# A change to a kernel

A Trainium2 kernel in Tile for eight cores. Each change is traced through the code before it is run; then its result is given, and at the end why.

## The inputs

From the reference program:

~~~python
kernel_name = 'mk_decoder_postln_d1_seqx_r8_ddc8bf'
~~~

The reference program's inputs, by name, type and shape, before any split over the cores:

~~~text
x: bfloat16 [4, 512, 128]
ctx_1024: bfloat16 [4, 77, 128]
L0_attn_W_qkv: bfloat16 [384, 128]
L0_attn_W_o: bfloat16 [128, 128]
L0_xattn_Wq: bfloat16 [128, 128]
L0_xattn_bq: bfloat16 [128]
L0_xattn_Wk: bfloat16 [128, 128]
L0_xattn_bk: bfloat16 [128]
L0_xattn_Wv: bfloat16 [128, 128]
L0_xattn_bv: bfloat16 [128]
L0_xattn_Wo: bfloat16 [128, 128]
L0_xattn_bo: bfloat16 [128]
L0_ffn_Wg: bfloat16 [128, 8]
L0_ffn_W1: bfloat16 [8, 128, 512]
L0_ffn_b1: bfloat16 [8, 512]
L0_ffn_W2: bfloat16 [8, 512, 128]
L0_ffn_b2: bfloat16 [8, 128]
~~~

## The kernel

This version passes the check below. Lines that stand in the diff are not repeated here, as marked.

~~~python
import contextlib
import numpy as np
import concourse.bass as bass
from concourse import mybir
BF = mybir.dt.bfloat16
F32 = mybir.dt.float32
I32 = mybir.dt.int32
ACTF = mybir.ActivationFunctionType
# ... lines 9 to 14 stand in the diff
EPS = 1e-5
BLKS = ((0, 3), (1, 2))
GROUP = [list(range(8))]
def input_shard_spec():
    return {
        "x": (("core_a", "core_b"), None, None),
        "ctx_1024": (("core_a", "core_b"), None, None),
    }
def _tables():
    import ml_dtypes
    slopes = np.array([(2.0 ** -0.5) ** (i + 1) for i in range(H)])
    pos = np.arange(128)
    tab = np.zeros((128, 3 * 128 + 4 * 32))
    tab[:, 0:128] = np.eye(128)
    tab[:, 128:256] = np.eye(128) - 1.0 / 128
    tab[:, 256:384] = pos[:, None] <= pos[None, :]
    for kb in range(4):
        blk = np.ones((128, H, 2))
        blk[:, :, 0] = np.exp(-slopes[None, :] * (kb * 128 + pos)[:, None])
        tab[:, 384 + kb * 32:416 + kb * 32] = blk.reshape(128, 32)
    tabf = np.zeros((128, 128 + 8))
    tabf[:, 0:128] = np.eye(128)
    for j in range(4):
        tabf[:, 128 + j] = ((pos % 32) // 8 == j) * HD ** -0.5
    for row in range(16):
        r, j = row // 2, row % 2
        tabf[row, 132] = 4 * (r // 2) + BLKS[r % 2][j]
    return np.ascontiguousarray(tab).astype(ml_dtypes.bfloat16), tabf.astype(np.float32)
def kernel(tc, ins, outs):
    nc = tc.nc
    out = outs[0]
    tab_np, tabf_np = _tables()
    tab_d = nc.inline_tensor(tab_np, name="tab")
    tabf_d = nc.inline_tensor(tabf_np, name="tabf")
    with contextlib.ExitStack() as es:
        cst = es.enter_context(tc.tile_pool(name="cst", bufs=1))
        wk = es.enter_context(tc.tile_pool(name="wk", bufs=2))
# ... lines 52 to 84 stand in the diff
        bvb = cst.tile([SK, D], BF, name="bvb")
        nc.sync.dma_start(out=bvb[:], in_=ins["L0_xattn_bv"][:].unsqueeze(0).to_broadcast([SK, D]))
# ... lines 87 to 92 stand in the diff
        nc.sync.dma_start(out=wg[:], in_=ins["L0_ffn_Wg"][:, :])
        for q in range(2):
            nc.sync.dma_start(
# ... lines 96 to 102 stand in the diff
        t_i = cst.tile([128, 1], I32, name="t_i")
        nc.vector.tensor_scalar(out=t_i[:], in0=pid_i[:], scalar1=1, scalar2=None, op0=ALU.bitwise_and)
# ... lines 105 to 115 stand in the diff
        nc.gpsimd.memset(ones[:], 1.0)
        onesd = cst.tile([128, 128], BF, name="onesd")
        nc.gpsimd.memset(onesd[:], 1.0 / 128)
        nonesd = cst.tile([128, 128], BF, name="nonesd")
        nc.gpsimd.memset(nonesd[:], -1.0 / 128)
        mhalf = cst.tile([128, 2], F32, name="mhalf")
# ... lines 122 to 142 stand in the diff
        for i, (ct_, add) in enumerate(((-1.0, 0.0), (-3.0, 3.0))):
            a = cst.tile([16, 1], F32, name=f"ordA{i}")
            nc.gpsimd.tensor_scalar(out=a[:], in0=tc_[0:16, :], scalar1=ct_, scalar2=add, op0=ALU.mult, op1=ALU.add)
            b = cst.tile([16, 1], F32, name=f"ordB{i}")
# ... lines 147 to 251 stand in the diff
            nc.vector.tensor_tensor(
# ... lines 253 to 270 stand in the diff
            nc.vector.tensor_scalar(
                out=junk[:], in0=sl, scalar1=1e-13, scalar2=0.0, op0=ALU.is_ge, op1=ALU.add, accum_out=good[:, i, n:n + 1]
            )
            nc.vector.tensor_scalar(
# ... lines 275 to 404 stand in the diff
        ez = cst.tile([128, 2, 8], F32, name="ez")
        nc.vector.scalar_tensor_tensor(out=ez[:], in0=th[:], scalar=1.0, in1=thn[:], op0=ALU.add, op1=ALU.mult)
        z = cst.tile([128, 2, 1], F32, name="z")
        nc.vector.reduce_sum(out=z[:], in_=ez[:], axis=AX.X)
        s2 = cst.tile([128, 2, 1], F32, name="s2")
        nc.vector.tensor_tensor(out=s2[:], in0=ez[:, :, 0:1], in1=ez[:, :, 1:2], op=ALU.add)
        den = cst.tile([128, 2, 1], F32, name="den")
        nc.vector.scalar_tensor_tensor(out=den[:], in0=z[:], scalar=1e-9, in1=s2[:], op0=ALU.mult, op1=ALU.add)
        nc.vector.reciprocal(out=den[:], in_=den[:])
        wts = cst.tile([128, 2, 2], F32, name="wts")
        nc.vector.tensor_tensor(out=wts[:], in0=ez[:, :, 0:2], in1=den[:].to_broadcast([128, 2, 2]), op=ALU.mult)
        wo = cst.tile([128, 2, 2, 8], F32, name="wo")
        nc.vector.tensor_tensor(
# ... lines 418 to 424 stand in the diff
            mm(cp[:, i, 0:16], pre[:, i, :], call[:, 0:16], start=False)
        mm(cp[:, 2, 0:17], ones[0:16, :], call[:], start=False)
        tot1 = cst.tile([128, 1, E], F32, name="tot1")
        nc.vector.tensor_scalar(out=tot1[:], in0=cp[:, 2:3, 0:8], scalar1=CAP, scalar2=None, op0=ALU.min)
        p2 = cst.tile([128, 2, 2, 8], F32, name="p2")
        nc.vector.tensor_copy(out=p2[:, :, 0, :], in_=cp[:, 0:2, 0:8])
        nc.vector.tensor_tensor(
            out=p2[:, :, 1, :], in0=cp[:, 0:2, 8:16], in1=tot1[:].to_broadcast([128, 2, 8]), op=ALU.add
        )
        kw = cst.tile([128, 2, 2, 8], F32, name="kw")
        nc.vector.scalar_tensor_tensor(out=kw[:], in0=p2[:], scalar=CAP, in1=wo[:], op0=ALU.is_le, op1=ALU.mult)
# ... lines 436 to 496 stand in the diff
~~~

## The check

Each version is built for the chip and then run in the instruction-level simulator with its race detector on. The run must end, and the outputs must be finite and agree with the reference within bounds. A version can fail by a data race, a semaphore race, a deadlock, NaN or inf, wrong values, a read of memory that it has not written, or a refusal by the build. The simulator fills memory that was never written with NaN and refuses most reads of bytes that still belong to an earlier tile. Tile gives a tile its slot at its first write; tiles of one tag take their slots in the order in which the code first writes them, while other ready work may be reordered; a deadlock over slots is found when the kernel is built. The race detector takes semaphore waits and drains, with what follows from them, as order. Queue order serves between TensorE's matmuls and transposes, except in the row-tile case below; on another engine it does not order a compute instruction's write after an earlier compute instruction's read, whatever the distance. It also counts as data races, when nothing orders them, two engines on one PSUM bank and 32-partition quadrant, reads included; two matmuls from different row tiles of one tiling mode into one bank and quadrant; and two Pool instructions in which different Q7 cores both read or both write the same 16 partitions, the cores being counted from each operand's start partition. A wait on an engine's compute instruction covers its earlier compute instructions. Most reads of SBUF or PSUM bytes last written under another tensor's name are refused, padding included.

## Change 1, to the kernel above

~~~diff
--- before.py
+++ after.py
@@ -9,6 +9,7 @@
 ALU = mybir.AluOpType
 AX = mybir.AxisListType
 PSUM = bass.MemoryType.PSUM
+ET = mybir.EngineType
 H, HD, D, E, HID = 16, 8, 128, 8, 512
 SK = 77
 CAP = 256.0
@@ -52,33 +53,34 @@
         pp = es.enter_context(tc.tile_pool(name="pp", bufs=4))
         ps_sc = es.enter_context(tc.tile_pool(name="ps_sc", bufs=2, space=PSUM))
         ps_b = es.enter_context(tc.tile_pool(name="ps_b", bufs=1, space=PSUM))
-        ps_f = es.enter_context(tc.tile_pool(name="ps_f", bufs=2, space=PSUM))
-        def fbank(shape, dt=F32, name="f"):
-            return ps_f.tile(shape, dt, name=name, tag="f")
+        ps_f = es.enter_context(tc.tile_pool(name="ps_f", bufs=1, space=PSUM))
+        def fbank(tag, shape, dt=F32, name="f"):
+            return ps_f.tile(shape, dt, name=name, tag=tag)
         def mm(o, lhsT, rhs, start=True, stop=True):
             nc.tensor.matmul(o, lhsT=lhsT, rhs=rhs, start=start, stop=stop, skip_group_check=True)
+        es.enter_context(tc.manual_schedule(engines={ET.PE, ET.Activation, ET.DVE, ET.SP}))
+        nc.scalar.preload_act_table_set("natural_log_exp_and_others")
+        ident_t = cst.tile([128, 128], BF, name="ident")
+        ident = ident_t[:]
+        nc.gpsimd.memset(ident, 1.0)
+        nc.gpsimd.affine_select(
+            out=ident, in_=ident, pattern=[[1, 128]], compare_op=ALU.is_equal, fill=0.0, base=0, channel_multiplier=-1
+        )
         pid_i = cst.tile([128, 1], I32, name="pid_i")
-        pidt = nc.partition_id_tensor
-        nc.sync.dma_start(out=pid_i[:], in_=pidt[:, :].bitcast(I32).to_broadcast([128, 1]))
-        tab = cst.tile([128, 512], BF, name="tab")
-        nc.scalar.dma_start(out=tab[:], in_=tab_d[:, :])
+        nc.sync.dma_start(out=pid_i[:], in_=nc.partition_id_tensor[:, :].bitcast(I32).to_broadcast([128, 1]))
         xs = cst.tile([128, 4, D], BF, name="xs")
         nc.sync.dma_start(out=xs[:], in_=ins["x"][:, :, :].rearrange("b (s p) d -> p (b s) d", p=128))
         wqkv = cst.tile([128, 3, D], BF, name="wqkv")
-        nc.scalar.dma_start(out=wqkv[:], in_=ins["L0_attn_W_qkv"][:, :].rearrange("(s p) d -> p s d", p=128))
+        nc.scalar.dma_start(out=wqkv[:], in_=ins["L0_attn_W_qkv"][:, :].rearrange("(p s) d -> p s d", s=3))
         tabf = cst.tile([128, 136], F32, name="tabf")
-        nc.sync.dma_start(out=tabf[:], in_=tabf_d[:, :])
+        nc.scalar.dma_start(out=tabf[:], in_=tabf_d[:, :])
+        tab = cst.tile([128, 512], BF, name="tab")
+        nc.sync.dma_start(out=tab[:], in_=tab_d[:, :])
         wx = cst.tile([128, 5, D], BF, name="wx")
         for i, n in enumerate(("L0_attn_W_o", "L0_xattn_Wo", "L0_xattn_Wk", "L0_xattn_Wv", "L0_xattn_Wq")):
             nc.gpsimd.dma_start(out=wx[:, i, :], in_=ins[n][:, :])
         cx = cst.tile([SK, D], BF, name="cx")
         nc.sync.dma_start(out=cx[:], in_=ins["ctx_1024"][:, :, :].rearrange("b s d -> (b s) d"))
-        w1 = cst.tile([128, E, HID], BF, name="w1")
-        w2 = cst.tile([128, E, 4, D], BF, name="w2")
-        for q in range(2):
-            nc.sync.dma_start(
-                out=w1[:, 4 * q:4 * q + 4, :], in_=ins["L0_ffn_W1"][4 * q:4 * q + 4, :, :].rearrange("e d h -> d e h")
-            )
         bcol = cst.tile([128, 3], BF, name="bcol")
         for i, n in enumerate(("L0_xattn_bq", "L0_xattn_bk", "L0_xattn_bo")):
             nc.sync.dma_start(out=bcol[:, i:i + 1], in_=ins[n][:].unsqueeze(1))
@@ -87,6 +89,12 @@
         b1t = cst.tile([128, HID], BF, name="b1t")
         nc.gpsimd.memset(b1t[:], 0.0)
         nc.sync.dma_start(out=b1t[0:E, :], in_=ins["L0_ffn_b1"][:, :])
+        w1 = cst.tile([128, E, HID], BF, name="w1")
+        w2 = cst.tile([128, E, 4, D], BF, name="w2")
+        for q in range(2):
+            nc.sync.dma_start(
+                out=w1[:, 4 * q:4 * q + 4, :], in_=ins["L0_ffn_W1"][4 * q:4 * q + 4, :, :].rearrange("e d h -> d e h")
+            )
         b2t = cst.tile([E, D], BF, name="b2t")
         nc.sync.dma_start(out=b2t[:], in_=ins["L0_ffn_b2"][:, :])
         wg = cst.tile([128, E], BF, name="wg")
@@ -96,7 +104,7 @@
                 out=w2[:, 4 * q:4 * q + 4, :, :],
                 in_=ins["L0_ffn_W2"][4 * q:4 * q + 4, :, :].rearrange("e (p c) d -> p e c d", p=128),
             )
-        ident, cmat, tri = tab[:, 0:128], tab[:, 128:256], tab[:, 256:384]
+        cmat, tri = tab[:, 128:256], tab[:, 256:384]
         walibi = tab[:, 384:512].rearrange("p (k h c) -> p k h c", k=4, c=2)
         identf = tabf[:, 0:128]
         hmask = [tabf[:, 128 + j:129 + j] for j in range(4)]
@@ -105,11 +113,11 @@
         tc_ = cst.tile([128, 1], F32, name="tcol")
         nc.vector.tensor_copy(out=tc_[:], in_=t_i[:])
         ncol = cst.tile([128, 1], F32, name="ncol")
-        nc.vector.tensor_scalar(out=ncol[:], in0=tc_[:], scalar1=-1.0, scalar2=1.0, op0=ALU.mult, op1=ALU.add)
+        nc.vector.tensor_scalar(out=ncol[:], in0=t_i[:], scalar1=-1.0, scalar2=1.0, op0=ALU.mult, op1=ALU.add)
+        idN = cst.tile([128, 128], BF, name="idN")
+        nc.vector.tensor_scalar(out=idN[:], in0=ident, scalar1=ncol[:], scalar2=None, op0=ALU.mult)
         idT = cst.tile([128, 128], BF, name="idT")
         nc.vector.tensor_scalar(out=idT[:], in0=ident, scalar1=tc_[:], scalar2=None, op0=ALU.mult)
-        idN = cst.tile([128, 128], BF, name="idN")
-        nc.vector.tensor_scalar(out=idN[:], in0=ident, scalar1=ncol[:], scalar2=None, op0=ALU.mult)
         zeros = cst.tile([128, 128], BF, name="zeros")
         nc.gpsimd.memset(zeros[:], 0.0)
         ones = cst.tile([128, 128], BF, name="ones")
@@ -122,21 +130,31 @@
         nc.gpsimd.memset(mhalf[:], -0.5)
         epsc = cst.tile([128, 1], F32, name="epsc")
         nc.gpsimd.memset(epsc[:], EPS)
-        warm = cst.tile([128, 1], F32, name="warm")
-        nc.scalar.activation(out=warm[:], in_=epsc[:], func=ACTF.Ln)
-        nc.scalar.activation(out=warm[:], in_=epsc[:], func=ACTF.Exp)
+        def pmul(o, src, col):
+            nc.gpsimd.tensor_scalar(out=o, in0=src, scalar1=col, scalar2=0.0, op0=ALU.mult, op1=ALU.add)
         masks = cst.tile([128, 2, 128], BF, name="masks")
-        nc.gpsimd.tensor_scalar(out=masks[:, 0, :], in0=tri, scalar1=tc_[:], scalar2=None, op0=ALU.max)
-        nc.gpsimd.tensor_scalar(out=masks[:, 1, :], in0=tri, scalar1=ncol[:], scalar2=None, op0=ALU.max)
+        antit = cst.tile([128, 128], BF, name="antit")
+        nc.gpsimd.tensor_scalar(out=antit[:], in0=tri, scalar1=-1.0, scalar2=1.0, op0=ALU.mult, op1=ALU.add)
+        pmul(masks[:, 0, :], antit[:], tc_[:])
+        nc.gpsimd.tensor_tensor(out=masks[:, 0, :], in0=masks[:, 0, :], in1=tri, op=ALU.add)
         wt = cst.tile([128, 5, H, 2], BF, name="wt")
         nc.gpsimd.tensor_copy(out=wt[:, 0:2], in_=walibi[:, 0:2])
-        nc.gpsimd.tensor_scalar(out=wt[:, 2], in0=walibi[:, 1], scalar1=tc_[:], scalar2=None, op0=ALU.mult)
-        nc.gpsimd.tensor_scalar(out=wt[:, 3], in0=walibi[:, 2], scalar1=ncol[:], scalar2=None, op0=ALU.mult)
+        va = cst.tile([128, 5, H, HD + 2], BF, name="va")
+        nc.gpsimd.tensor_copy(out=va[:, 0, :, HD:HD + 2], in_=wt[:, 0])
+        pmul(wt[:, 2], walibi[:, 1], tc_[:])
+        pmul(wt[:, 3], walibi[:, 2], ncol[:])
+        pmul(masks[:, 1, :], antit[:], ncol[:])
+        nc.gpsimd.tensor_tensor(out=masks[:, 1, :], in0=masks[:, 1, :], in1=tri, op=ALU.add)
         wa = cst.tile([128, H, 2], BF, name="wa")
-        nc.gpsimd.tensor_scalar(out=wa[:], in0=walibi[:, 2], scalar1=tc_[:], scalar2=None, op0=ALU.mult)
+        pmul(wa[:], walibi[:, 2], tc_[:])
         wb = cst.tile([128, H, 2], BF, name="wb")
-        nc.gpsimd.tensor_scalar(out=wb[:], in0=walibi[:, 3], scalar1=ncol[:], scalar2=None, op0=ALU.mult)
+        pmul(wb[:], walibi[:, 3], ncol[:])
         nc.gpsimd.tensor_tensor(out=wt[:, 4], in0=wa[:], in1=wb[:], op=ALU.add)
+        nc.gpsimd.tensor_copy(out=va[:, 1:5, :, HD:HD + 2], in_=wt[:, 1:5])
+        bcf = cst.tile([128, 3], F32, name="bcf")
+        nc.gpsimd.tensor_copy(out=bcf[:, 0:2], in_=bcol[:, 0:2])
+        vx = cst.tile([SK, H, HD + 1], BF, name="vx")
+        nc.gpsimd.memset(vx[:, :, HD:HD + 1], 1.0)
         pidf = cst.tile([16, 1], F32, name="pidf")
         nc.gpsimd.tensor_copy(out=pidf[:], in_=pid_i[0:16, :])
         pre = cst.tile([16, 2, 128], BF, name="pre")
@@ -147,105 +165,86 @@
             nc.gpsimd.tensor_scalar(out=b[:], in0=pidf[:], scalar1=2.0, scalar2=a[:], op0=ALU.mult, op1=ALU.add)
             m1 = cst.tile([16, 1], F32, name=f"ordM{i}")
             nc.gpsimd.tensor_scalar(out=m1[:], in0=tabf[0:16, 132:133], scalar1=b[:], scalar2=None, op0=ALU.is_lt)
-            nc.gpsimd.tensor_scalar(out=pre[:, i, :], in0=ones[0:16, :], scalar1=m1[:], scalar2=None, op0=ALU.mult)
+            pmul(pre[:, i, :], ones[0:16, :], m1[:])
+        wgf = cst.tile([128, E], F32, name="wgf")
+        nc.gpsimd.tensor_copy(out=wgf[:], in_=wg[:])
+        sel = cst.tile([128, 2, 2], BF, name="sel")
+        nc.gpsimd.memset(sel[:], 0.0)
+        nc.gpsimd.memset(sel[:, 0, 0:1], 1.0)
+        nc.gpsimd.memset(sel[:, 1, 1:2], 1.0)
+        nc.gpsimd.tensor_scalar(
+            out=b1t[0:E, :], in0=b1t[0:E, :], scalar1=1.0 / 128, scalar2=0.0, op0=ALU.mult, op1=ALU.add
+        )
         xT = cst.tile([128, 6, 128], BF, name="xT")
         wT = cst.tile([128, 3, 128], BF, name="wT")
-        tpw = fbank([128, 3, 128], name="tpw")
-        for i in range(3):
-            mm(tpw[:, i, :], wqkv[:, i, :], ident, start=(i == 0))
-        nc.scalar.copy(out=wT[:], in_=tpw[:])
         xa = ps_sc.tile([128, 2, 512], F32, name="xa", tag="sc")
         SEL = (
             (0, 0, ((0, ident),)),
-            (0, 1, ((2, idN), (1, idT))),
-            (1, 0, ((0, idN), (1, idT))),
-            (1, 1, ((3, idN), (1, idT))),
+            (1, 0, ((0, idN[:]), (1, idT[:]))),
+            (0, 1, ((2, idN[:]), (1, idT[:]))),
+            (1, 1, ((3, idN[:]), (1, idT[:]))),
             (1, 2, ((1, ident),)),
-            (1, 3, ((3, idN), (2, idT))),
+            (1, 3, ((3, idN[:]), (2, idT[:]))),
         )
-        for bank, col, terms in SEL:
+        for bank_, col, terms in SEL[0:4]:
             for n, (s, idm) in enumerate(terms):
-                mm(xa[:, bank, col * 128:(col + 1) * 128], xs[:, s, :], idm[:] if idm is not ident else ident,
-                   start=(col == 0 and n == 0), stop=True)
+                mm(xa[:, bank_, col * 128:(col + 1) * 128], xs[:, s, :], idm, start=(col == 0 and n == 0))
         nc.vector.tensor_copy(out=xT[:, 0:2, :].rearrange("p s q -> p (s q)"), in_=xa[:, 0, 0:256])
         nc.scalar.copy(out=xT[:, 2:4, :].rearrange("p s q -> p (s q)"), in_=xa[:, 1, 0:256])
-        nc.vector.tensor_copy(out=xT[:, 4:6, :].rearrange("p s q -> p (s q)"), in_=xa[:, 1, 256:512])
-        qk = ps_sc.tile([128, 2, 512], F32, name="qk", tag="sc")
+        tpw = fbank("fA", [128, 3, 128], name="tpw")
+        tpv = tpw[:].rearrange("d s q -> d (s q)").rearrange("d (p s) -> d s p", s=3)
+        for i in range(3):
+            mm(tpv[:, i, :], wqkv[:, i, :], ident, start=(i == 0))
+        nc.vector.tensor_copy(out=wT[:, 0:2, :], in_=tpw[:, 0:2, :])
+        xb = ps_b.tile([128, 512], F32, name="xb", tag="bk0")
+        for col, (s, idm) in ((0, (1, ident)), (1, (3, idN[:])), (1, (2, idT[:]))):
+            mm(xb[:, col * 128:(col + 1) * 128], xs[:, s, :], idm, start=(col == 0))
         qbd = cst.tile([128, 3, 4, 128], BF, name="qbd")
         kT = cst.tile([128, 4, 128], BF, name="kT")
-        mm(qk[:, 0, 0:256], wT[:, 0, :], xT[:, 2:4, :])
-        mm(qk[:, 1, 0:256], wT[:, 1, :], xT[:, 0:2, :])
-        def qmask(eng, lo, n, j, src):
-            o = qbd[:, lo:lo + n, j, :]
+        qk = ps_sc.tile([128, 2, 512], F32, name="qk", tag="sc")
+        kb_ = ps_b.tile([128, 512], F32, name="kb", tag="bk1")
+        mm(kb_[:, 0:256], wT[:, 1, :], xT[:, 0:2, :])
+        for n in range(2):
+            mm(qk[:, n, 0:256], wT[:, 0, :], xT[:, 2:4, :])
+        def qmask(eng, slot, j):
+            o, src = qbd[:, slot, j, :], qk[:, eng, slot * 128:(slot + 1) * 128]
             if eng == 0:
                 nc.scalar.activation(out=o, in_=src, func=ACTF.Copy, scale=hmask[j])
             else:
                 nc.vector.tensor_scalar(out=o, in0=src, scalar1=hmask[j], scalar2=None, op0=ALU.mult)
-        qsrc = qk[:, 0, 0:256].rearrange("p (s q) -> p s q", s=2)
-        qmask(0, 0, 2, 0, qsrc)
-        nc.vector.tensor_copy(out=kT[:, 0:2, :].rearrange("p s q -> p (s q)"), in_=qk[:, 1, 0:256])
-        qmask(1, 0, 2, 1, qsrc)
-        qmask(0, 0, 2, 2, qsrc)
-        qmask(1, 0, 2, 3, qsrc)
-        mm(qk[:, 0, 256:384], wT[:, 0, :], xT[:, 5, :], start=False)
-        mm(qk[:, 1, 256:512], wT[:, 1, :], xT[:, 4:6, :], start=False)
-        vp = fbank([128, 4, H, HD], name="vp")
-        for n, s in enumerate((0, 1, 4, 5)):
-            mm(vp[:, n], xT[:, s, :], wT[:, 2, :], start=(n == 0))
-        va = cst.tile([128, 5, H, HD + 2], BF, name="va")
-        nc.gpsimd.tensor_copy(out=va[:, :, :, HD:HD + 2], in_=wt[:])
+        nc.vector.tensor_copy(out=kT[:, 0:2, :].rearrange("p s q -> p (s q)"), in_=kb_[:, 0:256])
+        for j in range(2):
+            qmask(0, 0, j)
+            qmask(1, 0, 2 + j)
+        nc.scalar.copy(out=wT[:, 2, :], in_=tpw[:, 2, :])
+        for j in range(2):
+            qmask(0, 1, j)
+            qmask(1, 1, 2 + j)
         def scale_v(s5, s):
             nc.vector.tensor_tensor(
                 out=va[:, s5, :, 0:HD], in0=vp[:, s], in1=wt[:, s5, :, 0:1].to_broadcast([128, H, HD]), op=ALU.mult
             )
-        scale_v(0, 0)
-        scale_v(2, 1)
-        qsrc = qk[:, 0, 256:384].unsqueeze(1)
-        for j in range(4):
-            qmask(1, 2, 1, j, qsrc)
-        nc.vector.tensor_copy(out=kT[:, 2:4, :].rearrange("p s q -> p (s q)"), in_=qk[:, 1, 256:512])
-        scale_v(3, 1)
-        scale_v(4, 3)
-        scale_v(1, 2)
-        wxT = cst.tile([128, 5, 128], BF, name="wxT")
-        tx = fbank([128, 4, 128], name="tx")
-        for i in range(4):
-            mm(tx[:, i, :], wx[:, i, :], cmat if i < 2 else ident, start=(i == 0))
-        nc.vector.tensor_copy(out=wxT[:, 0:4, :], in_=tx[:])
-        woT, woxT, wkxT, wvxT, wqxT = (wxT[:, i, :] for i in range(5))
-        tx2 = fbank([128, 512], name="tx2")
-        mm(tx2[:, 0:128], wx[:, 4, :], ident)
-        mm(tx2[:, 128:128 + SK], cx[:], ident[0:SK, 0:SK], start=False)
-        bcf = cst.tile([128, 3], F32, name="bcf")
-        mm(tx2[:, 256:257], cmat, bcol[:, 2:3], start=False)
-        nc.vector.tensor_copy(out=wqxT, in_=tx2[:, 0:128])
-        cT = cst.tile([128, SK], BF, name="cT")
-        nc.vector.tensor_copy(out=cT[:], in_=tx2[:, 128:128 + SK])
-        nc.vector.tensor_copy(out=bcf[:, 2:3], in_=tx2[:, 256:257])
-        nc.gpsimd.tensor_copy(out=bcf[:, 0:2], in_=bcol[:, 0:2])
-        kv = fbank([128, 512], name="kv")
-        mm(kv[:, 0:SK], wkxT, cT[:])
-        mm(kv[0:SK, 128:256], cT[:], wvxT, start=False)
-        kx0 = cst.tile([128, SK], BF, name="kx0")
-        nc.vector.tensor_scalar(out=kx0[:], in0=kv[:, 0:SK], scalar1=bcf[:, 1:2], scalar2=None, op0=ALU.add)
-        kbd = cst.tile([128, 4, SK], BF, name="kbd")
-        for j in range(4):
-            nc.gpsimd.tensor_scalar(out=kbd[:, j, :], in0=kx0[:], scalar1=hmask[j], scalar2=None, op0=ALU.mult)
-        vx = cst.tile([SK, H, HD + 1], BF, name="vx")
-        nc.gpsimd.memset(vx[:, :, HD:HD + 1], 1.0)
-        nc.vector.tensor_tensor(
-            out=vx[:, :, 0:HD], in0=kv[0:SK, 128:256].rearrange("p (h d) -> p h d", h=H),
-            in1=bvb[:].rearrange("p (h d) -> p h d", h=H), op=ALU.add,
-        )
+        def late_setup():
+            nc.vector.tensor_copy(out=xT[:, 4:6, :].rearrange("p s q -> p (s q)"), in_=xb[:, 0:256])
+            for n in range(2):
+                mm(qk[:, n, 256:384], wT[:, 0, :], xT[:, 5, :], start=False)
+            nc.vector.tensor_copy(out=wT[:, 2, :], in_=tpw[:, 2, :])
+            mm(kb_[:, 256:512], wT[:, 1, :], xT[:, 4:6, :], start=False)
+            for n, s in enumerate((0, 1, 4, 5)):
+                mm(vp[:, n], xT[:, s, :], wT[:, 2, :], start=(n == 0))
+        vp = fbank("fB", [128, 4, H, HD], name="vp")
         def bank(i, width):
             t = ps_b.tile([128, 512], F32, name=f"bk{i}", tag=f"bk{i}")
-            return t[:, 0:H * width].rearrange("p (h c) -> p h c", h=H), t[:, 160:288], t[:, 288:416]
+            return t[:, 0:H * width].rearrange("p (h c) -> p h c", h=H), t[:, 160:288], t[:, 288:416], t[:, 416:424]
         good = cst.tile([128, 2, 4], F32, name="good")
         x1r = [cst.tile([128, 128], F32, name=f"x1r{i}") for i in range(2)]
-        x2f = [cst.tile([128, 128], F32, name=f"x2f{i}") for i in range(2)]
         u = cst.tile([128, 2, 128], BF, name="u")
         acc = [cst.tile([128, D], F32, name=f"acc{i}") for i in range(2)]
-        def project(pvt, ca, cb, wo, resid):
+        qx = [cst.tile([128, 128], BF, name=f"qx{i}") for i in range(2)]
+        lg = cst.tile([128, 2, E], F32, name="lg")
+        banks = [None, None]
+        def heads_out(i):
+            pvt, ca, cb, _ = banks[i]
             rl = wk.tile([128, H, 1], F32, name="rl")
             nc.vector.reciprocal(out=rl[:], in_=pvt[:, :, HD:HD + 1])
             at = wk.tile([128, H, HD], BF, name="at")
@@ -253,18 +252,6 @@
                 out=at[:], in0=pvt[:, :, 0:HD], in1=rl[:].to_broadcast([128, H, HD]), op=ALU.mult
             )
             mm(cb, at[:].rearrange("p h d -> p (h d)"), ident)
-            aT = wk.tile([128, 128], BF, name="aT")
-            nc.vector.tensor_copy(out=aT[:], in_=cb)
-            mm(ca, resid[0], resid[1], stop=False)
-            mm(ca, wo, aT[:], start=False)
-        def rstd(ca, cb):
-            sq = wk.tile([128, 128], BF, name="sq")
-            nc.scalar.activation(out=sq[:], in_=ca, func=ACTF.Square)
-            mm(cb, onesd[:], sq[:])
-            r = wk.tile([128, 128], F32, name="r")
-            nc.scalar.activation(out=r[:], in_=cb, func=ACTF.Ln, bias=epsc[:])
-            nc.scalar.activation(out=r[:], in_=r[:], func=ACTF.Exp, scale=-0.5)
-            return r
         def guard(pvt, lo, hi, i, n):
             sl = pvt[:, :, lo:hi]
             junk = wk.tile([128, H, hi - lo], BF, name="junk")
@@ -275,130 +262,293 @@
                 out=junk[:], in0=sl, scalar1=1e13, scalar2=0.0, op0=ALU.is_le, op1=ALU.add,
                 accum_out=good[:, i, n + 1:n + 2],
             )
-        banks = [bank(i, HD + 2) for i in range(2)]
-        for i in range(2):
-            mm(banks[i][0], zeros[:], va[:, 0], stop=False)
-        def self_slot(ks, qs, mk, vs):
-            for gp in range(2):
-                sc = ps_sc.tile([128, 2, 512], F32, name="sc", tag="sc")
-                for gi in range(2):
-                    g = gp * 2 + gi
-                    r = slice(32 * g, 32 * g + 32)
+        def chain1(i):
+            pvt, ca, cb, _ = banks[i]
+            heads_out(i)
+            mm(ca, cmat, xT[:, 2 if i == 0 else 5, :], stop=False)
+            yield
+            aT = wk.tile([128, 128], BF, name="aT")
+            nc.vector.tensor_copy(out=aT[:], in_=cb)
+            mm(ca, woT, aT[:], start=False)
+            yield
+            sq = wk.tile([128, 128], BF, name="sq")
+            nc.scalar.activation(out=sq[:], in_=ca, func=ACTF.Square)
+            mm(cb, onesd[:], sq[:])
+            caf = wk.tile([128, 128], BF, name="caf")
+            nc.vector.tensor_copy(out=caf[:], in_=ca)
+            yield
+            r = wk.tile([128, 128], F32, name="r")
+            nc.scalar.activation(out=r[:], in_=cb, func=ACTF.Ln, bias=epsc[:])
+            mm(cb, wqxT, caf[:])
+            nc.scalar.activation(out=r[:], in_=r[:], func=ACTF.Exp, scale=-0.5)
+            yield
+            q = wk.tile([128, 128], F32, name="q")
+            nc.vector.tensor_tensor(out=q[:], in0=cb, in1=r[:], op=ALU.mult)
+            nc.vector.tensor_scalar(out=qx[i][:], in0=q[:], scalar1=bcf[:, 0:1], scalar2=None, op0=ALU.add)
+            yield
+            nc.vector.tensor_tensor(out=x1r[i][:], in0=ca, in1=r[:], op=ALU.mult)
+            nc.gpsimd.tensor_scalar(
+                out=x1r[i][:], in0=x1r[i][:], scalar1=1.0, scalar2=bcf[:, 2:3], op0=ALU.mult, op1=ALU.add
+            )
+            guard(pvt, HD, HD + 2, i, 0)
+        def chain2(i):
+            pvt, ca, cb, lgp = banks[i]
+            heads_out(i)
+            mm(ca, x1r[i][:], identf, stop=False)
+            yield
+            aT = wk.tile([128, 128], BF, name="aT")
+            nc.vector.tensor_copy(out=aT[:], in_=cb)
+            mm(ca, aT[:], woxT, start=False)
+            yield
+            st = wk.tile([128, 6], F32, name="st2")
+            nc.vector.bn_stats(out=st[:], in_=ca)
+            mv = wk.tile([128, 2], F32, name="mv2")
+            nc.vector.bn_aggr(out=mv[:], in_=st[:])
+            rs = wk.tile([128, 1], F32, name="rs")
+            nc.vector.tensor_scalar(out=mv[:, 1:2], in0=mv[:, 1:2], scalar1=EPS, scalar2=None, op0=ALU.add)
+            nc.gpsimd.tensor_tensor(out=rs[:], in0=mv[:, 1:2], in1=mhalf[:, 0:1], op=ALU.pow)
+            nc.vector.tensor_scalar(out=acc[i][:], in0=ca, scalar1=rs[:], scalar2=None, op0=ALU.mult)
+            yield
+            nc.tensor.transpose(cb, acc[i][:], identf)
+            yield
+            nc.vector.tensor_scalar(out=u[:, i, :], in0=cb, scalar1=1.0, scalar2=None, op0=ALU.add)
+            x2t = wk.tile([128, 128], F32, name="x2t")
+            nc.vector.tensor_copy(out=x2t[:], in_=cb)
+            yield
+            mm(lgp, x2t[:], wgf[:])
+            nc.vector.tensor_copy(out=lg[:, i, :], in_=lgp)
+            guard(pvt, HD, HD + 1, i, 2)
+        SLOT = {
+            "A": (0, 0, masks[:, 0, :], ((0, 0),)),
+            "B": (1, 1, masks[:, 1, :], ((2, 0), (3, 1))),
+            "C": (0, 2, None, ((0, 1),)),
+            "D": (2, 2, None, ((1, 1),)),
+            "E": (3, 2, tri, ((4, 1),)),
+        }
+        sc_t, pr_t = {}, {}
+        def S(key):
+            s, gp = key
+            sc = ps_sc.tile([128, 2, 512], F32, name="sc", tag="sc")
+            sc_t[key] = sc
+            for gi in range(2):
+                g = gp * 2 + gi
+                r = slice(32 * g, 32 * g + 32)
+                if s in SLOT:
+                    ks, qs, _, _ = SLOT[s]
                     mm(sc[:, gi, :], kT[r, ks, :], qbd[r, qs, :, :].rearrange("p j q -> p (j q)"))
-                pr = pp.tile([128, 2, 4, 128], BF, name="pr", tag="pr")
-                nc.scalar.activation(out=pr[:].rearrange("p a j q -> p a (j q)"), in_=sc[:], func=ACTF.Exp)
-                if mk is not None:
-                    flat = pr[:].rearrange("p a j q -> p (a j) q")
-                    nc.vector.tensor_tensor(
-                        out=flat, in0=flat, in1=mk.unsqueeze(1).to_broadcast([128, 8, 128]), op=ALU.mult
-                    )
-                for gi in range(2):
+                else:
                     for j in range(4):
-                        h = (gp * 2 + gi) * 4 + j
-                        for vslot, blk in vs:
+                        mm(sc[0:SK, gi, j * 128:(j + 1) * 128], kbd[r, j, :], qx[s][r, :], start=(j == 0))
+        def X(key):
+            s, gp = key
+            pr = pp.tile([128, 2, 4, 128], BF, name="pr", tag="pr")
+            pr_t[key] = pr
+            n = 128 if s in SLOT else SK
+            nc.scalar.activation(
+                out=pr[0:n].rearrange("p a j q -> p a (j q)"), in_=sc_t.pop(key)[0:n], func=ACTF.Exp
+            )
+        def M(key):
+            mk = SLOT[key[0]][2]
+            if mk is not None:
+                flat = pr_t[key][:].rearrange("p a j q -> p (a j) q")
+                nc.vector.tensor_tensor(
+                    out=flat, in0=flat, in1=mk.unsqueeze(1).to_broadcast([128, 8, 128]), op=ALU.mult
+                )
+        def P(key):
+            s, gp = key
+            pr = pr_t.pop(key)
+            for gi in range(2):
+                for j in range(4):
+                    h = (gp * 2 + gi) * 4 + j
+                    if s in SLOT:
+                        for vslot, blk in SLOT[s][3]:
                             mm(banks[blk][0][:, h, :], pr[:, gi, j, :], va[:, vslot, h, :], start=False, stop=False)
-        def chain1(i):
-            pvt, ca, cb = banks[i]
-            project(pvt, ca, cb, woT, (cmat, xT[:, 2 if i == 0 else 5, :]))
-            r = rstd(ca, cb)
-            x1b = wk.tile([128, 128], BF, name="x1b")
-            nc.vector.tensor_tensor(out=x1b[:], in0=ca, in1=r[:], op=ALU.mult)
-            mm(cb, wqxT, x1b[:])
-            qx = wk.tile([128, 128], BF, name="qx")
-            nc.vector.tensor_scalar(out=qx[:], in0=cb, scalar1=bcf[:, 0:1], scalar2=None, op0=ALU.add)
-            nc.vector.tensor_tensor(out=x1r[i][:], in0=ca, in1=r[:], op=ALU.mult)
-            nc.gpsimd.tensor_scalar(out=x1r[i][:], in0=x1r[i][:], scalar1=bcf[:, 2:3], scalar2=None, op0=ALU.add)
-            guard(pvt, HD, HD + 2, i, 0)
-            return qx
-        def cross(i, qx):
-            banks[i] = bank(i, HD + 1)
-            pvt = banks[i][0]
-            mm(pvt, zeros[0:SK, :], vx[:], stop=False)
-            for gp in range(2):
-                sc = ps_sc.tile([128, 2, 512], F32, name="sc", tag="sc")
-                for gi in range(2):
-                    g = gp * 2 + gi
-                    r = slice(32 * g, 32 * g + 32)
-                    for j in range(4):
-                        mm(sc[0:SK, gi, j * 128:(j + 1) * 128], kbd[r, j, :], qx[r, :], start=(j == 0))
-                pr = pp.tile([128, 2, 4, 128], BF, name="pr", tag="pr")
-                nc.scalar.activation(
-                    out=pr[0:SK].rearrange("p a j q -> p a (j q)"), in_=sc[0:SK], func=ACTF.Exp
-                )
-                for gi in range(2):
-                    for j in range(4):
-                        h = (gp * 2 + gi) * 4 + j
-                        mm(pvt[:, h, :], pr[0:SK, gi, j, :], vx[:, h, :], start=False, stop=False)
-        lg_p = fbank([128, 2, E], name="lgp")
-        wgf = cst.tile([128, E], F32, name="wgf")
-        nc.gpsimd.tensor_copy(out=wgf[:], in_=wg[:])
-        def chain2(i):
-            pvt, ca, cb = banks[i]
-            project(pvt, ca, cb, woxT, (identf, x1r[i][:]))
-            r = rstd(ca, cb)
-            nc.vector.tensor_tensor(out=x2f[i][:], in0=ca, in1=r[:], op=ALU.mult)
-            nc.vector.tensor_scalar(out=u[:, i, :], in0=x2f[i][:], scalar1=1.0, scalar2=None, op0=ALU.add)
-            mm(lg_p[:, i, :], x2f[i][:], wgf[:], start=(i == 0))
-            nc.tensor.transpose(cb, x2f[i][:], identf)
-            nc.vector.tensor_copy(out=acc[i][:], in_=cb)
-            guard(pvt, HD, HD + 1, i, 2)
+                    else:
+                        mm(banks[s][0][:, h, :], pr[0:SK, gi, j, :], vx[:, h, :], start=False, stop=False)
         w1f = cst.tile([128, E, 4, 128], BF, name="w1f")
-        nc.gpsimd.tensor_scalar(out=b1t[0:E, :], in0=b1t[0:E, :], scalar1=1.0 / 128, scalar2=None, op0=ALU.mult)
         def fold(e):
-            v = fbank([128, HID], name="v")
+            v = fbank("fA" if e % 2 == 0 else "fB", [128, HID], name="v")
             mm(v[:], nonesd[:], w1[:, e, :], stop=False)
             mm(v[:], ident[:, e:e + 1].to_broadcast([128, 128]), b1t[:], start=False)
             nc.vector.tensor_tensor(
                 out=w1f[:, e].rearrange("d c p -> d p c"), in0=v[:].rearrange("d (p c) -> d p c", c=4),
                 in1=w1[:, e, :].rearrange("d (p c) -> d p c", c=4), op=ALU.add,
             )
-        self_slot(0, 0, masks[:, 0, :], ((0, 0),))
-        self_slot(1, 1, masks[:, 1, :], ((2, 0), (3, 1)))
-        self_slot(3, 2, tri, ((4, 1),))
-        qx_lo = chain1(0)
-        self_slot(0, 2, None, ((0, 1),))
-        self_slot(2, 2, None, ((1, 1),))
-        cross(0, qx_lo)
-        qx_hi = chain1(1)
-        cross(1, qx_hi)
-        chain2(0)
-        chain2(1)
-        for e in range(E):
-            fold(e)
-        gwarm = wk.tile([128, 1], F32, name="gwarm")
-        nc.scalar.activation(out=gwarm[:], in_=x2f[1][:, 0:1], func=ACTF.Gelu_apprx_tanh)
+        wxT = cst.tile([128, 5, 128], BF, name="wxT")
+        woT, woxT, wkxT, wvxT, wqxT = (wxT[:, i, :] for i in range(5))
+        cT = cst.tile([128, SK], BF, name="cT")
+        kx0 = cst.tile([128, SK], BF, name="kx0")
+        kbd = cst.tile([128, 4, SK], BF, name="kbd")
+        xt = {}
+        def cross_setup(step):
+            if step == 0:
+                tx = fbank("fA", [128, 4, 128], name="tx")
+                for i in range(4):
+                    mm(tx[:, i, :], wx[:, i, :], cmat if i < 2 else ident, start=(i == 0))
+                nc.vector.tensor_copy(out=wxT[:, 0:4, :], in_=tx[:])
+            elif step == 1:
+                tx2 = fbank("fB", [128, 512], name="tx2")
+                mm(tx2[:, 0:SK], cx[:], ident[0:SK, 0:SK])
+                mm(tx2[:, 128:256], wx[:, 4, :], ident, start=False)
+                mm(tx2[:, 256:257], cmat, bcol[:, 2:3], start=False)
+                nc.vector.tensor_copy(out=cT[:], in_=tx2[:, 0:SK])
+                nc.vector.tensor_copy(out=wqxT, in_=tx2[:, 128:256])
+                nc.vector.tensor_copy(out=bcf[:, 2:3], in_=tx2[:, 256:257])
+            elif step == 2:
+                kv = fbank("fA", [128, 512], name="kv")
+                mm(kv[:, 0:SK], wkxT, cT[:])
+                mm(kv[0:SK, 128:256], cT[:], wvxT, start=False)
+                nc.vector.tensor_scalar(out=kx0[:], in0=kv[:, 0:SK], scalar1=bcf[:, 1:2], scalar2=None, op0=ALU.add)
+                for j in range(4):
+                    pmul(kbd[:, j, :], kx0[:], hmask[j])
+                nc.vector.tensor_tensor(
+                    out=vx[:, :, 0:HD], in0=kv[0:SK, 128:256].rearrange("p (h d) -> p h d", h=H),
+                    in1=bvb[:].rearrange("p (h d) -> p h d", h=H), op=ALU.add,
+                )
+        SELF = [(s, gp) for s in "ABCED" for gp in range(2)]
+        SEQ = SELF + [(0, 0), (0, 1)]
+        S(SEQ[0])
+        S(SEQ[1])
+        late_setup()
+        scale_v(0, 0)
+        c_lo = c_hi = None
+        for n, key in enumerate(SELF):
+            X(key)
+            if n == 0:
+                banks[0] = bank(0, HD + 2)
+                mm(banks[0][0], zeros[:], va[:, 0], stop=False)
+            S(SEQ[n + 2])
+            if n in (5, 6, 7, 8, 9):
+                next(c_lo, None)
+            M(key)
+            if n == 0:
+                scale_v(2, 1)
+                scale_v(3, 1)
+                for j in range(4):
+                    qmask(1, 2, j)
+                nc.vector.tensor_copy(out=kT[:, 2:4, :].rearrange("p s q -> p (s q)"), in_=kb_[:, 256:512])
+                banks[1] = bank(1, HD + 2)
+                mm(banks[1][0], zeros[:], va[:, 0], stop=False)
+            if n == 1:
+                scale_v(4, 3)
+                scale_v(1, 2)
+                cross_setup(0)
+            if n in (2, 3):
+                cross_setup(n - 1)
+            P(key)
+            if n == 3:
+                c_lo = chain1(0)
+                next(c_lo)
+            if n in (4, 6, 7, 8):
+                fold((4, 6, 7, 8).index(n))
+        for _ in c_lo:
+            pass
+        banks[0] = bank(0, HD + 1)
+        mm(banks[0][0], zeros[0:SK, :], vx[:], stop=False)
+        c_hi = chain1(1)
+        next(c_hi)
+        X((0, 0))
+        next(c_hi)
+        P((0, 0))
+        fold(4)
+        next(c_hi)
+        X((0, 1))
+        next(c_hi)
+        P((0, 1))
+        next(c_hi)
+        S((1, 0))
+        S((1, 1))
+        for _ in c_hi:
+            pass
+        banks[1] = bank(1, HD + 1)
+        mm(banks[1][0], zeros[0:SK, :], vx[:], stop=False)
+        c_lo = chain2(0)
+        next(c_lo)
+        X((1, 0))
+        next(c_lo)
+        fold(5)
+        P((1, 0))
+        X((1, 1))
+        next(c_lo)
+        fold(6)
+        next(c_lo)
+        P((1, 1))
+        nc.scalar.preload_act_table_set("gelu_apprx_tanh_and_others")
+        next(c_lo)
+        c_hi = chain2(1)
+        next(c_hi)
+        hT_t = {}
+        def L1(i, p):
+            hp = ps_sc.tile([128, 2, 4, 128], F32, name="hp", tag="sc")
+            for n in range(2):
+                for c in range(4):
+                    mm(hp[:, n, c, :], w1f[:, 2 * p + n, c, :], u[:, i, :], start=(c == 0))
+            hT = pp.tile([128, 2, 4, 128], BF, name="hT", tag="hT")
+            nc.scalar.activation(out=hT[:], in_=hp[:], func=ACTF.Gelu_apprx_tanh)
+            hT_t[i, p] = hT
+        ys = {}
+        def L2(i, p):
+            hT = hT_t.pop((i, p))
+            y = ys[i, p // 2]
+            for n in range(2):
+                col = (2 * p + n) % 4
+                for c in range(4):
+                    mm(y[:, col, :], hT[:, n, c, :], w2[:, 2 * p + n, c, :], start=(col == 0 and c == 0))
+        def mix(i, p):
+            for n in range(2):
+                e = 2 * p + n
+                nc.vector.scalar_tensor_tensor(
+                    out=acc[i][:], in0=ys[i, p // 2][:, e % 4, :], scalar=comb[:, i, e:e + 1], in1=acc[i][:],
+                    op0=ALU.mult, op1=ALU.add,
+                )
+        L1(0, 0)
+        next(c_hi)
+        fold(7)
+        for _ in c_lo:
+            pass
+        ys[0, 0] = ps_b.tile([128, 4, D], F32, name="ylo", tag="bk0")
+        next(c_hi)
+        L1(0, 1)
+        next(c_hi)
+        L2(0, 0)
+        next(c_hi)
+        next(c_hi, None)
+        L1(0, 2)
+        for _ in c_hi:
+            pass
         mx = cst.tile([128, 2, 8], F32, name="mx")
         for i in range(2):
-            nc.vector.max(out=mx[:, i, :], in_=lg_p[:, i, :])
+            nc.vector.max(out=mx[:, i, :], in_=lg[:, i, :])
         oh = cst.tile([128, 2, 17], BF, name="oh")
         nc.vector.tensor_tensor(
             out=oh[:, :, 0:16].rearrange("p i (k e) -> p i k e", k=2),
-            in0=lg_p[:].unsqueeze(2).to_broadcast([128, 2, 2, 8]),
+            in0=lg[:].unsqueeze(2).to_broadcast([128, 2, 2, 8]),
             in1=mx[:, :, 0:2].unsqueeze(3).to_broadcast([128, 2, 2, 8]), op=ALU.is_equal,
         )
         gs = cst.tile([128, 2, 2], F32, name="gs")
-        nc.gpsimd.tensor_tensor(out=gs[:], in0=good[:, :, 0:2], in1=good[:, :, 2:4], op=ALU.add)
-        gt = cst.tile([128, 2, 1], F32, name="gt")
-        nc.gpsimd.tensor_tensor(out=gt[:], in0=gs[:, :, 0:1], in1=gs[:, :, 1:2], op=ALU.add)
-        nc.gpsimd.tensor_scalar(out=oh[:, :, 16:17], in0=gt[:], scalar1=95.5, scalar2=None, op0=ALU.is_lt)
-        sel = cst.tile([128, 2, 2], BF, name="sel")
-        nc.gpsimd.memset(sel[:], 0.0)
-        nc.gpsimd.memset(sel[:, 0, 0:1], 1.0)
-        nc.gpsimd.memset(sel[:, 1, 1:2], 1.0)
-        ct_p = fbank([2, 17], name="ctp")
+        nc.vector.tensor_tensor(out=gs[:], in0=good[:, :, 0:2], in1=good[:, :, 2:4], op=ALU.add)
+        nc.vector.tensor_tensor(out=gs[:, :, 0:1], in0=gs[:, :, 0:1], in1=gs[:, :, 1:2], op=ALU.add)
+        nc.vector.tensor_scalar(out=oh[:, :, 16:17], in0=gs[:, :, 0:1], scalar1=95.5, scalar2=None, op0=ALU.is_lt)
+        rt = fbank("fB", [128, 512], name="rt")
+        ct_p, cp, cbp = rt[0:2, 16:33], rt[:, 64:160].rearrange("p (i k) -> p i k", i=3), rt[0:E, 160:416]
+        yb = rt[:, 160:416].rearrange("p (i d) -> p i d", i=2)
         for i in range(2):
-            mm(ct_p[:], sel[:, i, :], oh[:, i, :], start=(i == 0), stop=(i == 1))
+            mm(ct_p, sel[:, i, :], oh[:, i, :], start=(i == 0), stop=(i == 1))
         ct = cst.tile([2, 17], BF, name="ct")
-        nc.vector.tensor_copy(out=ct[:], in_=ct_p[:])
+        nc.vector.tensor_copy(out=ct[:], in_=ct_p)
         call = cst.tile([16, 17], BF, name="call")
         with tc.collective(replica_groups=GROUP, shared_outs=[call[:]], sems=1) as cc:
             (recv,) = cc.sems
             inc = cc.remote_dma_broadcast_einops(call[:], ct[:], remote_sem=recv, repeat="R p f -> S (R p) f")
             cc.wait_inc(recv, inc, acquire=[call[:]])
         dm = cst.tile([128, 2, 8], F32, name="dm")
-        nc.gpsimd.tensor_tensor(out=dm[:], in0=mx[:], in1=mx[:, :, 0:1].to_broadcast([128, 2, 8]), op=ALU.subtract)
+        nc.vector.tensor_tensor(out=dm[:], in0=mx[:], in1=mx[:, :, 0:1].to_broadcast([128, 2, 8]), op=ALU.subtract)
         th = cst.tile([128, 2, 8], F32, name="th")
         nc.scalar.activation(out=th[:], in_=dm[:], func=ACTF.Tanh, scale=0.5)
+        L2(0, 1)
+        ys[0, 1] = fbank("fA", [128, 4, D], name="ylo2")
+        L1(0, 3)
+        L2(0, 2)
         thn = cst.tile([128, 2, 8], F32, name="thn")
         nc.vector.tensor_scalar(out=thn[:], in0=th[:], scalar1=-1.0, scalar2=1.0, op0=ALU.mult, op1=ALU.add)
         nc.vector.reciprocal(out=thn[:], in_=thn[:])
@@ -418,7 +568,11 @@
             out=wo[:], in0=oh[:, :, 0:16].rearrange("p i (k e) -> p i k e", k=2),
             in1=wts[:].unsqueeze(3).to_broadcast([128, 2, 2, 8]), op=ALU.mult,
         )
-        cp = fbank([128, 3, 32], name="cp")
+        L1(1, 0)
+        L2(0, 3)
+        ys[1, 0] = ps_b.tile([128, 4, D], F32, name="yhi", tag="bk1")
+        L1(1, 1)
+        L2(1, 0)
         for i in range(2):
             mm(cp[:, i, 0:16], tri, oh[:, i, 0:16], start=(i == 0), stop=False)
         for i in range(2):
@@ -436,61 +590,52 @@
         comb = cst.tile([128, 2, E], F32, name="comb")
         nc.vector.tensor_tensor(out=comb[:], in0=kw[:, :, 0, :], in1=kw[:, :, 1, :], op=ALU.add)
         combb = cst.tile([128, 2, E], BF, name="combb")
-        nc.gpsimd.tensor_copy(out=combb[:], in_=comb[:])
-        cb_p = fbank([E, 2, 128], name="cbp")
+        nc.vector.tensor_copy(out=combb[:], in_=comb[:])
         for i in range(2):
-            mm(cb_p[:, i, :], combb[:, i, :], ident, start=(i == 0))
+            mm(cbp[:, 128 * i:128 * i + 128], combb[:, i, :], ident, start=(i == 0))
         cbT = cst.tile([E, 2, 128], BF, name="cbT")
-        nc.vector.tensor_copy(out=cbT[:], in_=cb_p[:])
-        yb = fbank([128, 2, D], name="yb")
+        nc.vector.tensor_copy(out=cbT[:].rearrange("p i d -> p (i d)"), in_=cbp)
+        L1(1, 2)
+        L2(1, 1)
         for i in range(2):
             mm(yb[:, i, :], cbT[:, i, :], b2t[:], start=(i == 0))
         for i in range(2):
             nc.vector.tensor_tensor(out=acc[i][:], in0=yb[:, i, :], in1=acc[i][:], op=ALU.add)
-        for e in range(E):
-            hp = ps_sc.tile([128, 4, 256], F32, name="hp", tag="sc")
-            for c in range(4):
-                mm(hp[:, c, :], w1f[:, e, c, :], u[:], start=(c % 2 == 0))
-            hT = pp.tile([128, 4, 256], BF, name="hT", tag="hT")
-            nc.scalar.activation(out=hT[:], in_=hp[:], func=ACTF.Gelu_apprx_tanh)
-            if e % 2:
-                b = (e // 2) % 2
-                yp = ps_b.tile([128, 2, D], F32, name="yp", tag=f"bk{b}")
-            else:
-                yp = fbank([128, 2, D], name="yp")
-            for i in range(2):
-                for c in range(4):
-                    mm(yp[:, i, :], hT[:, c, i * 128:(i + 1) * 128], w2[:, e, c, :], start=(i == 0 and c == 0))
-            for i in range(2):
-                nc.vector.scalar_tensor_tensor(
-                    out=acc[i][:], in0=yp[:, i, :], scalar=comb[:, i, e:e + 1], in1=acc[i][:], op0=ALU.mult, op1=ALU.add
-                )
-        mv = cst.tile([128, 2, 2], F32, name="mv")
-        for i in range(2):
-            st = wk.tile([128, 6], F32, name="st")
-            nc.vector.bn_stats(out=st[:], in_=acc[i][:])
-            nc.vector.bn_aggr(out=mv[:, i, :], in_=st[:])
-        ve = cst.tile([128, 2], F32, name="ve")
-        nc.vector.tensor_scalar(out=ve[:], in0=mv[:, :, 1], scalar1=EPS, scalar2=None, op0=ALU.add)
-        rs = cst.tile([128, 2], F32, name="rs")
-        nc.gpsimd.tensor_tensor(out=rs[:], in0=ve[:], in1=mhalf[:], op=ALU.pow)
+        for p in range(4):
+            mix(0, p)
+        L1(1, 3)
+        ys[1, 1] = fbank("fB", [128, 4, D], name="yhi2")
+        L2(1, 2)
         every = cst.tile([128, 8, 2 * D], BF, name="every")
         ov = out.rearrange("b (k t w) d -> t b k (w d)", t=64, w=2)
         mine = cst.tile([128, 2, D], BF, name="mine")
-        for i in range(2):
+        def finish_norm(i):
+            st = wk.tile([128, 6], F32, name="st")
+            nc.vector.bn_stats(out=st[:], in_=acc[i][:])
+            mv = wk.tile([128, 2], F32, name="mv")
+            nc.vector.bn_aggr(out=mv[:], in_=st[:])
+            rs = wk.tile([128, 1], F32, name="rsf")
+            nc.vector.tensor_scalar(out=mv[:, 1:2], in0=mv[:, 1:2], scalar1=EPS, scalar2=None, op0=ALU.add)
+            nc.gpsimd.tensor_tensor(out=rs[:], in0=mv[:, 1:2], in1=mhalf[:, 0:1], op=ALU.pow)
             nc.vector.tensor_scalar(
-                out=mine[:, i, :], in0=acc[i][:], scalar1=mv[:, i, 0:1], scalar2=rs[:, i:i + 1],
-                op0=ALU.subtract, op1=ALU.mult,
-            )
-        with tc.collective(replica_groups=GROUP, shared_outs=[every[:]], sems=2) as cc:
-            for i in range(2):
-                dst = every[64 * i:64 * i + 64]
+                out=mine[:, i, :], in0=acc[i][:], scalar1=mv[:, 0:1], scalar2=rs[:], op0=ALU.subtract, op1=ALU.mult
+            )
+        def send(i):
+            dst = every[64 * i:64 * i + 64]
+            with tc.collective(replica_groups=GROUP, shared_outs=[dst], sems=1) as cc:
                 inc = cc.remote_dma_broadcast_einops(
-                    dst, mine[:, i, :], remote_sem=cc.sems[i], repeat="R (t w) d -> S t R (w d)", sizes={"w": 2}
+                    dst, mine[:, i, :], remote_sem=cc.sems[0], repeat="R (t w) d -> S t R (w d)", sizes={"w": 2}
                 )
-            for i in range(2):
-                cc.wait_inc(cc.sems[i], inc, acquire=[every[64 * i:64 * i + 64]])
-        for i in range(2):
-            ev = every[64 * i:64 * i + 64].rearrange("t (b u) f -> t b u f", u=2)
+                cc.wait_inc(cc.sems[0], inc, acquire=[dst])
+            ev = dst.rearrange("t (b u) f -> t b u f", u=2)
             for t in range(2):
                 (nc.sync if t == 0 else nc.scalar).dma_start(out=ov[:, :, BLKS[t][i], :], in_=ev[:, :, t, :])
+        finish_norm(0)
+        mix(1, 0)
+        mix(1, 1)
+        L2(1, 3)
+        mix(1, 2)
+        mix(1, 3)
+        finish_norm(1)
+        send(0)
+        send(1)
~~~

### Trace

1. Hunks in order.
- `ET` is added.
- Pools: `ps_f` goes to `bufs=1` with tags `fA`/`fB`. `manual_schedule` covers PE, Activation, DVE and SP. `ident` is made on Pool. DMAs are reordered, and `wqkv` loads as `(p s)`.
- `ident` leaves `tab`, `ncol` reads `t_i`, and `idN` moves.
- Pool setup: `pmul`, `antit`, `masks`, `wt`, `va`, `bcf`, `vx`, `wgf`, `sel` and the `b1t` scaling.
- Attention: `xa`, `tpw`, `xb` (bk0), `kb_` (bk1), `qk`, `late_setup`. `chain1`/`chain2` become generators, followed by `S`/`X`/`M`/`P`, `fold`, `cross_setup` and one interleaved issue order.
- Tail: `L1`/`L2`/`mix`, the shared bank `rt`, `finish_norm`, and two `send` collectives with one semaphore each.

2. PSUM space. Tag `sc` holds [128,2,512] F32, 4 KiB, 2 banks, times 2 bufs = 4 banks. bk0 and bk1 take 2, fA and fB take 2. The sum is 8 banks of 2 KiB, exactly the 16 KiB per partition that the Trainium skill's PSUM page gives. It fits.

3. `wqkv`. Partition p, index s holds row 3p+s. `tpv[:, i, :]` writes flat column 3p+i, so `tpw[:, 0, :]` is rows 0 to 127. The three writes cover 384 columns of one bank with `start` on i=0 only, so the other two overwrite cleared columns. The layout is right.

4. `xT`. `SEL[0:4]` fills bank 0 columns 0, 1 (`xT` 0, 1) and bank 1 columns 0, 1 (`xT` 2, 3). `xb` gives `xT` 4 from source 1, and `xT` 5 from 3 by `idN` plus 2 by `idT`. Each bank has one `start`, on its first matmul, so the second term adds. This matches the removed six-entry loop.

5. Do the `sc` slots close a cycle early on? First writes go `xa`, `qk`, S(A,0), S(A,1). `qk` lives on: `late_setup` writes its columns 256:384, and `qmask(1, 2, j)` reads them in trip n=0. S(A,0) takes `xa`'s slot. S(A,1) stands on PE ahead of `late_setup`, so it cannot wait for `qk`. The slot of S(A,0) frees after X(A,0), which on Activation needs only S(A,0); with slots drawn from a free pool, S(A,1) takes that one. S(B,0) then follows X(A,1) or the release of `qk`, and neither needs S(B,0). There is no cycle on that account.

6. Single-slot tags. bk0: `xb` is read in `late_setup`, before `banks[0]`. bk1: `kb_[:, 256:512]` is copied to `kT` in n=0, before the `banks[1]` matmul. fB: `vp` has its last read at n=1 (`scale_v(1, 2)`), and `tx2` is written at n=2. fA: `tpw` is last read in `late_setup`, `tx` comes at n=1, `kv` at n=3, and folds from n=4. Each earlier tile's last reader is printed ahead of the next tile's first write.

7. Accumulation in `banks`. In `heads_out`, `mm(cb, ...)` starts, then `mm(ca, ..., stop=False)` starts; `mm(ca, woT, aT[:], start=False)` follows with no `start` in that bank between them. The PSUM page says the start clears bits, not data, so `pvt` survives for `guard`. Bank 0's P matmuls end at n=3 (A and B only), where `chain1(0)` begins. This is sound.

8. `chain1` by hand for `c_lo`. The yields are: (1) after `mm(ca, cmat, ...)`; (2) after `mm(ca, woT, aT[:], ...)`; (3) after `caf`; (4) after the `Exp`; (5) after `nc.vector.tensor_scalar(out=qx[i][:], ...)`. The remainder is `x1r` and `guard`. So `qx[i]` is written in the fifth `next`.
The calls are one at n=3 (`c_lo = chain1(0)`, `next(c_lo)`), then `if n in (5, 6, 7, 8, 9)`. So n=3 is the first, n=5 the second, n=6 the third, n=7 the fourth, n=8 the fifth; n=9 runs the remainder.

9. Who reads `qx[0]`? `S(key)` for s=0 takes the else branch: `mm(sc[0:SK, gi, ...], kbd[r, j, :], qx[s][r, :], ...)`. `SELF` has 10 entries and `SEQ = SELF + [(0, 0), (0, 1)]`, so `SEQ[10]` is (0,0). The loop calls `S(SEQ[n + 2])`, which is S((0,0)) in trip n=8.

10. Order inside trip n=8: `X(key)`, then `S(SEQ[n + 2])`, then `if n in (5, 6, 7, 8, 9): next(c_lo, None)`. The read of `qx[0]` is traced before the fifth `next`. Could another line have written it? `qx` is created by `cst.tile([128, 128], BF, name=f"qx{i}")`, and the only write is in `chain1`. Could Tile put the write first? Dependencies follow traced accesses, so a later write becomes a write after this read, and PE and DVE are under the manual schedule as well. The eight matmuls of S((0,0)) therefore read bytes that nothing has written.

11. The same question for the high half. `c_hi = chain1(1)` receives five `next` calls before `S((1, 0))`, so `qx[1]` exists there. S((0,1)) at n=9 follows the n=8 write. Only S((0,0)) is one trip early.

12. `chain2`. `ca` is token-major: `x1r.T` plus `aT.T @ woxT`. The stages are `heads_out` with the `x1r` matmul, `aT` and the projection, statistics and `acc`, transpose, `u`; the remainder is `lg` and `guard`. For `c_lo` the fifth `next` stands after the gelu table preload and ahead of `L1(0, 0)`, so `u[:, 0, :]` is written first there. Omitting the mean is right, because `cmat` centres the inputs.

13. `rt`. `ct_p` uses columns 16:33, `cp` 64:160, and `cbp` and `yb` share 160:416, with `cbT` copied before `yb`. `cp` finishes accumulating before `cbp`'s start. No clash shows.

14. Weighing: the unwritten read of `qx[0]` in trip n=8 holds on every schedule, since it is fixed by trace order. The slot question of step 5 closes under free-pool allocation. The forecast is a failure by a read of a tile that was never written, whether Tile reports it because `qx0` has no slot yet or the simulator meets its NaN fill.

Verdict before the run: it reads memory that it has not written, or goes out of bounds (chance of passing: 4 in 100).

### Result

The version read memory that it had not written, or went out of bounds.

~~~text
concourse.bass_interp.WorkerFailure: Worker process crashed during simulation: 1 (exit code 1), 2 (exit code 1), 3 (exit code 1), 4 (exit code 1), 5 (exit code 1), 6 (exit code 1), 7 (exit code 1), 8 (exit code 1)
Worker 1 raised RuntimeError: Attempt to read data for sbuf tensor qx0_269 (id: 60) accessed memory that's uninitialized
(The other workers' errors are in this exception's `raised`, and on stderr.)
~~~

## Trying a fix

Steps 9 and 10 of the trace found this fault. The message's tensor `qx0_269` is `qx[0]`, named `qx0`, which S((0, 0)) reads in trip n=8 before the fifth `next`. The refill must follow the chain stage; swapping the two keeps every chain stage in its trip.

~~~diff
--- before.py
+++ after.py
@@ -418,7 +418,7 @@
                 banks[0] = bank(0, HD + 2)
                 mm(banks[0][0], zeros[:], va[:, 0], stop=False)
-            S(SEQ[n + 2])
             if n in (5, 6, 7, 8, 9):
                 next(c_lo, None)
+            S(SEQ[n + 2])
             M(key)
             if n == 0:
~~~

In trip n=8 the fifth `next` now writes `qx[0]` before S((0, 0)) reads it, and `kbd` is complete since n=3. Slots of `sc` keep their order, each still freed by an earlier X, and the chain's waits point only to earlier work, so no cycle appears. The high half already has this order. What remains is a fault in the tail that the crash hid, such as one in the two `send` collectives or in the values. Chance of passing: 77 in 100.

The patched version passed the check.

The run confirms the order mended: `qx0` is written before S((0, 0)) reads it, and nothing else fails the check (simulator only, not run on a chip). The patch cures the fault. In n=5, 6 and 7 it gives up the look-ahead standing on PE ahead of the chain's matmul; swapping in n=8 alone would have sufficed. The forecast's "each still freed by an earlier X" is false of S(A,0) and S(A,1), which are printed before every X, and of S(B,0), which follows the later-printed X(A,1) or release of `qk`.

## Why change 1 failed

The rule is that in straight-line code a tile's read traced before its first write finds nothing written to that tile, and the dependency tracking can only make the write follow. It comes from the code and the message. Before the change `chain1(0)` ran whole and returned its tile to `qx_lo`, which `cross(0, qx_lo)` took as an argument, so the read could not be printed first. A chip (not run) would be harmed too. PE would take whatever bytes lie there as the low block's cross queries for the first two head groups, giving wrong scores.

The trace in hindsight. Steps 8 to 10 decided it, and recounting agrees: fifth `next` in n=8, `SEQ[10]` = (0, 0), `S` printed before `next`, 2 × 4 = 8 matmuls. Step 11's five `next(c_hi)` before `S((1, 0))` also recount.

Step 14 left open whether Tile or the simulator would object; the message settles it: the version built, and the simulation refused the read. Step 5 rested on an assumed free-pool allocation. The slot order is the same in the patched version, whose pass shows that no build deadlock follows from it. No second fault showed.

To carry over. When straight-line stages become generators advanced inside a software-pipelined loop, count the `next` calls trip by trip and check that the yield stage writing a tile is issued before the look-ahead call (`S(SEQ[n + 2])` here) that reads it, including the order within the same trip.
